# A change to a kernel

A Trainium2 kernel in raw Bass. Each change is traced through the code before it is run; then its result is given, and at the end why.

## The inputs

From the reference program:

~~~python
kernel_name = 'mk_gnn_resnorm_d4_gnn_r16_e42ae9'
~~~

The reference program's inputs, by name, type and shape:

~~~text
x: float32 [6250, 128]
src: int32 [100000]
dst: int32 [100000]
edge_attr_4: float32 [100000, 4]
edge_attr_8: float32 [100000, 8]
node_vec1: float32 [6250, 1]
L0_gnn_w_lin1_s: float32 [32, 32]
L0_gnn_w_lin1_v: float32 [32, 32]
L0_gnn_fc_w1: float32 [8, 64]
L0_gnn_fc_w2: float32 [64, 128]
L0_gnn_w_lin2_s: float32 [64, 32]
L0_gnn_w_lin2_v: float32 [64, 32]
L1_gnn_W0: float32 [128, 256]
L1_gnn_b0: float32 [256]
L1_gnn_W1: float32 [256, 256]
L1_gnn_b1: float32 [256]
L1_gnn_W2: float32 [256, 256]
L1_gnn_b2: float32 [256]
L1_gnn_W3: float32 [256, 128]
L1_gnn_b3: float32 [128]
L1_gnn_a0: float32 [1]
L1_gnn_a1: float32 [1]
L1_gnn_a2: float32 [1]
L1_gnn_g0: float32 [256]
L1_gnn_beta0: float32 [256]
L1_gnn_g1: float32 [256]
L1_gnn_beta1: float32 [256]
L1_gnn_g2: float32 [256]
L1_gnn_beta2: float32 [256]
L2_gnn_W_self: float32 [128, 128]
L2_gnn_b_self: float32 [128]
L2_gnn_W_neigh: float32 [128, 128]
L2_gnn_b_neigh: float32 [128]
L3_gnn_W_src: float32 [128, 128]
L3_gnn_W_dst: float32 [128, 128]
L3_gnn_att_src: float32 [2, 64]
L3_gnn_att_dst: float32 [2, 64]
L3_gnn_bias: float32 [128]
L3_gnn_prelu_w: float32 [128]
~~~

## The kernel

This version passes the check below. Parts that the changes do not touch are left out, as marked.

~~~python
import numpy as np
import concourse.bass as bass
from concourse import mybir
from contextlib import ExitStack
F32 = mybir.dt.float32
I32 = mybir.dt.int32
F16 = mybir.dt.float16
U32 = mybir.dt.uint32
ALU = mybir.AluOpType
ACT = mybir.ActivationFunctionType
AX = mybir.AxisListType
P = 128
# ... lines 13 to 23 left out
G8 = 8
NG = 104
RING = 4
NCH = NG * G8
assert NCH >= (TC * P + NB * (P - 1)) // P
SCG = TC // G8
# ... lines 30 to 44 left out
        self.sem, self.n = sem, 0
class Steps:
    def __init__(self, eng, count):
        self.eng, self.c, self.turn, self.per, self.k = eng, count, None, 0, 0
    def loop(self, turn, per):
        self.turn, self.per, self.k = turn, per, 0
# ... lines 51 to 54 left out
    def __call__(self, ins):
        ins.then_inc(self.c.sem, 1)
        if self.turn is None:
# ... lines 58 to 61 left out
    def reached(self):
        return self.c.n if self.turn is None else self.turn * self.per + (self.c.n + self.k)
    def wait(self, but=0):
        self.eng.wait_ge(self.c.sem, self.reached() - but)
class Chip:
    def __init__(self, nc, ctx):
        self.nc, self.ctx = nc, ctx
        sb = self.sb
        self.ps = ctx.enter_context(nc.psum_tensor("ps", [P, 8, 512], F32))
# ... lines 71 to 86 left out
        self.hot = sb("hot", [P, 2, G8, P])
        self.pay = sb("pay", [P, 2, G8, PW])
        self.iota_c = self.hot[0:64, 0, :, :].rearrange("p j n -> p (j n)")[:, 0:NCH]
        sem = self.sem
# ... lines 91 to 101 left out
        self.mm = sem("chunk_multiplied")
        self.added = sem("chunk_added")
# ... lines 104 to 160 left out
def sort_dve(c, s, dve, k, banks):
# ... lines 162 to 166 left out
    value, ones, total = in_banks(banks[2]), c.ps[:, banks[1], 0:1], in_banks(banks[1])
# ... lines 168 to 208 left out
    st(dve.tensor_scalar(s.ci[:, :], c.ps[:, banks[0], 0:NB], float(P - 1), None, ALU.add)).wait()
# ... lines 210 to 215 left out
    st(dve.tensor_tensor(base[:, :], s.exc[:, :], c.ps[:, banks[1], 0:NB], ALU.add)).wait()
# ... lines 217 to 219 left out
    st(dve.tensor_copy(s.end_t[0:NB, :], c.ps[0:NB, banks[2], 0:1])).wait()
# ... lines 221 to 223 left out
    for i, bank in enumerate((banks[3], banks[0])):
        st(dve.tensor_copy(c.bin_of[k][0:1, i * (NCH // 2):(i + 1) * (NCH // 2)], c.ps[0:1, bank, 0:NCH // 2]))
# ... lines 226 to 256 left out
def sort_pe(c, s, pe, banks):
    pe.wait_ge(s.counted.sem, s.counted.n + 1)
    pe.matmul(c.ps[:, banks[0], 0:NB], c.ones[:, :], s.cnt[:, :], start=True, stop=True)
    pe.matmul(c.ps[:, banks[1], 0:NB], c.upper[:, :], s.cnt[:, :], start=True, stop=True).then_inc(s.summed.sem, 1)
    pe.wait_ge(s.ended.sem, s.ended.n + 1)
    pe.transpose(c.ps[0:NB, banks[2], 0:P], s.inc[:, :], c.ident[:, :]).then_inc(s.turned.sem, 1)
    pe.wait_ge(s.passed.sem, s.passed.n + 1)
    half = NCH // 2
    for i, bank in enumerate((banks[3], banks[0])):
        last = pe.matmul(c.ps[0:1, bank, 0:half], c.ones[0:NT, 0:1], s.past[0:NT, i * half:(i + 1) * half],
# ... lines 267 to 271 left out
def fields(c, s, dve, index, place, of_index, of_place):
# ... lines 273 to 275 left out
    st(dve.tensor_copy(of_place, s.lof[place])).wait()
# ... lines 277 to 365 left out
def groups(eng, total, body, ahead=0, per=2):
# ... lines 367 to 369 left out
    with eng.Fori(1, turns - (ahead > 0)) as i:
        for h in range(per):
            body(i, h)
    if ahead:
# ... lines 374 to 379 left out
def after(i, h, by=1, per=2):
    if h + by < per:
        return i, h + by
    return None if isinstance(i, int) and i == NG // per - 1 else (i + 1, h + by - per)
def first(i):
    return isinstance(i, int) and i == 0
# ... lines 386 to 389 left out
def scatter_dst(c, A, s):
    nc = c.nc
    m = s.m
    n0 = SCG // 2
    def all_groups(eng, body):
        groups(eng, SCG, lambda i, h: body(i, h, G8))
        body(n0, 0, G8)
        body(n0, 1, REST)
    with nc.Block() as block:
        @block.sync
        def _(sp):
            def load(i, h, n):
                q = 2 * i + h
                width = G8 * P if n == G8 else E - SCG * G8 * P
                if not first(i):
# ... lines 405 to 408 left out
        def _(pe):
            def mlp(i, h, n):
                q = 2 * i + h
                pe.wait_ge(m.ea[h].sem, i * 16 + (m.ea[h].n + 16))
                for b in range(2):
                    w = min(512, n * P - 512 * b)
                    if not (first(i) and h == 0):
# ... lines 416 to 418 left out
                for b in range(2):
                    pe.wait_ge(m.silu.sem, q * 2 + (m.silu.n + b + 1))
                    if not (first(i) and h == 0):
# ... lines 422 to 428 left out
            with pe.Fori(SCG // 4, n0) as i:
                mlp(i, 0, G8)
                mlp(i, 1, G8)
            mlp(n0, 0, G8)
            mlp(n0, 1, REST)
# ... lines 434 to 440 left out
            st(dve.tensor_scalar(s.vsrc, s.vsrc, 1.0, None, ALU.add))
        @block.scalar
        def _(act):
            def payload(i, h, n):
                q = 2 * i + h
                for b in range(2):
                    w = min(512, n * P - 512 * b)
                    act.wait_ge(m.h_mm.sem, q * 2 + (m.h_mm.n + b + 1))
                    if not (first(i) and h == 0):
                        act.wait_ge(m.w_mm.sem, q * 2 + (m.w_mm.n + b - 1))
                    nc.scalar.activation(s.hid[:, b, 0:w], c.ps[0:64, b, 0:w], ACT.Silu).then_inc(m.silu.sem, 1)
                if not first(i):
                    act.wait_ge(m.sc[h].sem, i * (16 * G8) + m.sc[h].n)
                nc.scalar.activation(c.pay[:, h, 0:n, EV:EV + 5], s.fld[:, at(q, G8, 0, n), 1:6], ACT.Copy)
                for b in range(2):
                    k = min(4, n - 4 * b)
                    act.wait_ge(m.w_mm.sem, q * 2 + (m.w_mm.n + b + 1))
                    w4 = c.ps[:, 2 + b, :].rearrange("p (j a t u) -> p j a t u", j=4, a=2, t=2)
                    to = c.pay[:, h, 4 * b:4 * b + k, 0:P].rearrange("p j (a t u) -> p j a t u", a=2, t=2)
                    nc.scalar.activation(to[:, :, :, 1, :], w4[:, 0:k, :, 1, :], ACT.Copy)
                    for j in range(k):
                        last = nc.scalar.activation(to[:, j, :, 0, :], w4[:, j, :, 0, :], ACT.Copy,
                                                    scale=s.attr[:, at(q, G8, 4 * b + j, 1), 0])
                    last.then_inc(m.copied.sem, 1)
            act.wait_ge(s.prefilled.sem, s.prefilled.n)
            act.wait_ge(s.attr_loaded.sem, s.attr_loaded.n)
            all_groups(act, payload)
        @block.gpsimd
        def _(pool):
            pool.wait_ge(s.prefilled.sem, s.prefilled.n)
            for q in range(SCG + 1):
                c.hold(pool, m.copied, m.copied.n + 2 * q + 2)
                for j in range(G8 if q < SCG else REST):
                    t = q * G8 + j
                    pool.indirect_dma_start(s.dst_rows, bass.IndirectOffsetOnAxis(ap=s.pos_i[:, t:t + 1], axis=0),
                                            c.pay[:, q % 2, j, :], None).then_inc(m.sc[q % 2].sem, 16)
            pool.wait_ge(m.sc[0].sem, m.sc[0].n + 16 * G8 * (n0 + 1))
            pool.wait_ge(m.sc[1].sem, m.sc[1].n + 16 * (G8 * n0 + REST))
    for x in (m.h_mm, m.silu, m.w_mm, m.copied):
        x.n += 2 * (SCG + 1)
    m.ea[0].n += 16 * (n0 + 1)
    m.ea[1].n += 16 * (n0 + 1)
    end_sort(s)
    m.sc[0].n += 16 * G8 * (n0 + 1)
    m.sc[1].n += 16 * (G8 * n0 + REST)
def keep_src(c, s):
    nc = c.nc
    with nc.Block() as block:
        @block.vector
        def _(dve):
            st = Steps(dve, c.dve)
            st(dve.tensor_copy(s.kept_place, s.pos["src"]))
            st(dve.tensor_copy(s.kept_value, s.vsrc))
def split_src(c, s, dve):
    st = Steps(dve, c.dve)
    st(dve.memset(s.columns[:, :, TC:NCH], 0.0))
    for i, kept in enumerate((s.kept_place, s.kept_value)):
        st(dve.tensor_copy(s.col_i, kept)).wait()
        st(dve.tensor_scalar(s.col_h, s.col_i, 10, None, ALU.arith_shift_right)).wait()
        st(dve.tensor_scalar(s.col_i, s.col_i, 1023, None, ALU.bitwise_and)).wait()
        st(dve.tensor_copy(s.columns[:, 2 * i, 0:TC], s.col_h))
        st(dve.tensor_copy(s.columns[:, 2 * i + 1, 0:TC], s.col_i)).wait()
def join_src(c, s, dve):
    v, st = c.nc.vector, Steps(dve, c.dve)
    st(v.tensor_copy(s.sum_i, s.sums[:, 1, :])).wait()
    st(v.tensor_scalar(s.sum_h, s.sum_i, 8, None, ALU.arith_shift_right))
    st(v.tensor_scalar(s.sum_i, s.sum_i, 255, None, ALU.bitwise_and)).wait()
    st(v.tensor_copy(s.sums[:, 1, :], s.sum_h))
    st(v.tensor_scalar(c.lo["src"][:, :], s.sum_i, -1.0, None, ALU.add)).wait()
    st(v.scalar_tensor_tensor(c.idx["src"][:, :], s.sums[:, 0, :], 4.0, s.sums[:, 1, :], ALU.mult, ALU.add))
def load_bins(c, eng, k, q):
    _, vals = c.nc.values_load_multi_w_load_instructions(
        c.bin_of[k][0:1, at(q, G8, 0, G8)], engines=[eng], min_val=0, max_val=NB - 1,
        skip_runtime_bounds_check_because="the sort makes them from 0 to NB - 1")
    return vals
PLACES = 3
def lay_places(c, act, bank=PLACES):
    act.activation(c.ps[:, bank, 0:P], c.iota[:, :], ACT.Copy).then_inc(c.places_laid.sem, 1)
def wait_places(c, dve):
    dve.wait_ge(c.places_laid.sem, c.places_laid.n + 1)
# ... lines 521 to 528 stand in the diff
    c.nc.vector.tensor_tensor(to, to, product, ALU.add).then_inc(c.added.sem, 1)
def end_pass(c, per):
    c.mm.n += NCH
    c.added.n += NCH
    c.hot_ready.n += NG
    c.places_laid.n += 1
    for g in c.gathered[0:per]:
        g.n += 16 * NCH // per
def messages(c, s, table):
    nc = c.nc
    m = s.m
    rows3 = s.all_rows.rearrange("(p j) w -> p j w", p=P)
    rows_of = lambda r: ring_rows(c, r, D)
    ahead = 3
    bank = lambda q, j: (q * G8 + j) % ahead
    scaled_in = lambda b, t, j: c.ps[:, 4 + 2 * b:6 + 2 * b, (j % 4) * 3 * MUL:(j % 4 + 1) * 3 * MUL] if t is None else \
        c.ps[:, 4 + 2 * b + t, 0:4 * 3 * MUL].rearrange("p (j a u) -> p j a u", j=4, a=3)
    plain_in = lambda b: c.ps[:, 4 + 2 * b:6 + 2 * b, 4 * 3 * MUL:4 * 4 * MUL].rearrange("p t (j u) -> p t j u", j=4)
    with nc.Block() as block:
        @block.sync
        def _(sp):
            def load(i, r):
                q = RING * i + r
                if not first(i):
                    c.hold(sp, c.mm, q * G8 + (c.mm.n - (RING - 1) * G8))
                    sp.wait_ge(m.kept.sem, q + (m.kept.n - RING + 1))
                sp.dma_start(s.pay4[:, r, :, :], rows3[:, at(q, G8, 0, G8), :]).then_inc(m.pay[r].sem, 16)
            written_out(NG, load, RING)
        @block.scalar
        def _(act):
            def indices(i, r):
                q = RING * i + r
                act.wait_ge(m.pay[r].sem, i * 16 + (m.pay[r].n + 16))
                nc.scalar.activation(c.idx["dst"][:, at(q, G8, 0, G8)], s.pay4[:, r, :, SRC],
                                     ACT.Copy).then_inc(c.idx_ready.sem, 1)
                nc.scalar.activation(c.lo["dst"][:, at(q, G8, 0, G8)], s.pay4[:, r, :, LO],
                                     ACT.Copy).then_inc(m.kept.sem, 1)
            def scaled(i, r):
                q = RING * i + r
                if after(i, r, 2, RING):
                    indices(*after(i, r, 2, RING))
                act.wait_ge(m.pay[r].sem, i * 16 + (m.pay[r].n + 16))
                for j in range(G8):
                    if j % 4 == 0 and q:
                        act.wait_ge(m.prod.sem, m.prod.n + q * 2 + j // 4 - 1)
                    if j % 4 == 0:
                        w02 = s.pay4[:, r, j:j + 4, 0:P].rearrange("p j (t u) -> p t j u", t=4)[:, 0:4:2, :, :]
                        for t in range(2):
                            nc.scalar.activation(plain_in(j // 4)[:, t, :, :], w02[:, t, :, :], ACT.Copy)
                    w13 = s.pay4[:, r, j, 0:P].rearrange("p (t u) -> p t u", t=4)[:, 1:4:2, :]
                    for a in range(3):
                        to = scaled_in(j // 4, None, j)[:, :, a * MUL:(a + 1) * MUL]
                        last = nc.scalar.activation(to, w13, ACT.Copy,
                                                    scale=s.pay4[:, r, j, EV + a:EV + a + 1])
                    if j % 4 == 3:
                        last.then_inc(m.scaled.sem, 1)
            lay_places(c, nc.scalar)
            indices(0, 0)
            indices(0, 1)
            written_out(NG, scaled, RING)
        @block.gpsimd
        def _(pool):
            def ready(q):
                c.hold(pool, c.idx_ready, c.idx_ready.n + q + 1)
                if q >= RING:
                    c.hold(pool, m.prod, m.prod.n + 2 * (q - RING + 1))
            gather(c, pool, "dst", table, lambda q, j: rows_of(q % RING)[:, j, :], ready)
        @block.vector
        def _(dve):
            def hot(i, r):
                q = RING * i + r
                dve.wait_ge(m.pay[r].sem, i * 16 + (m.pay[r].n + 16))
                if not (first(i) and r < 2):
                    dve.wait_ge(c.mm.sem, q * G8 + (c.mm.n - G8))
                one_hot(c, r % 2, s.pay4[:, r, :, LO:LO + 1])
            def products(i, r, b, step):
                q = RING * i + r
                js = slice(4 * b, 4 * b + 4)
                w = plain_in(b)
                g = rows_of(r)[:, js, :].rearrange("p j (t u) -> p j t u", t=4)
                if step == 0:
                    if b == 0:
                        dve.wait_ge(c.gathered[r].sem, i * (16 * G8) + (c.gathered[r].n + 16 * G8))
                    if not (first(i) and r == 0):
                        dve.wait_ge(c.mm.sem, q * G8 + (c.mm.n + 4 * b + 4 - G8))
                    dve.wait_ge(m.scaled.sem, q * 2 + (m.scaled.n + b + 1))
                    if not (first(q) and b == 0):
                        dve.wait_ge(m.prod.sem, q * 2 + (m.prod.n + b))
                    nc.vector.tensor_tensor(s.dot, scaled_in(b, 1, 0), g[:, :, 1:4, :],
                                            ALU.mult).then_inc(m.dotted.sem, 1)
                elif step == 1:
                    nc.vector.tensor_tensor(s.prod4[:, js, 0, MUL:2 * MUL], w[:, 0, :, :], g[:, :, 0, :], ALU.mult)
                elif step == 2:
                    nc.vector.tensor_tensor(s.prod4[:, js, 1:4, 0:MUL], scaled_in(b, 0, 0),
                                            g[:, :, 0:1, :].broadcast_to([P, 4, 3, MUL]), ALU.mult)
                elif step == 3:
                    nc.vector.tensor_tensor(s.prod4[:, js, 1:4, MUL:2 * MUL],
                                            w[:, 1, :, :].unsqueeze(2).broadcast_to([P, 4, 3, MUL]), g[:, :, 1:4, :], ALU.mult)
                else:
                    dve.wait_ge(m.dotted.sem, q * 2 + (m.dotted.n + b + 1))
                    nc.vector.tensor_reduce(s.prod4[:, js, 0, 0:MUL], s.dot.rearrange("p j a u -> p j u a"),
                                            AX.X, ALU.add).then_inc(m.prod.sem, 1)
            def reduce(i, r):
                q = RING * i + r
                bins = load_bins(c, mybir.EngineType.DVE, "dst", q)
                products(i, r, 1, 0)
                for j in range(4):
                    add_chunk(c, dve, q, j, bins[j], AU, c.ps[:, bank(q, j):bank(q, j) + 1, 0:AU])
                    products(i, r, 1, j + 1)
                if after(i, r, 1, RING):
                    hot(*after(i, r, 1, RING))
                    products(*after(i, r, 1, RING), 0, 0)
                for j in range(4, G8):
                    add_chunk(c, dve, q, j, bins[j], AU, c.ps[:, bank(q, j):bank(q, j) + 1, 0:AU])
                    if after(i, r, 1, RING):
                        products(*after(i, r, 1, RING), 0, j - 3)
            wait_places(c, dve)
            hot(0, 0)
            for step in range(5):
                products(0, 0, 0, step)
            written_out(NG, reduce, RING)
        @block.tensor
        def _(pe):
            def product(i, r):
                q = RING * i + r
                pe.wait_ge(c.hot_ready.sem, q + (c.hot_ready.n + 1))
                for j in range(G8):
                    if j % 4 == 0:
                        pe.wait_ge(m.prod.sem, q * 2 + (m.prod.n + j // 4 + 1))
                    if q or j >= ahead:
                        pe.wait_ge(c.added.sem, q * G8 + (c.added.n + j - ahead + 1))
                    pe.matmul(c.ps[:, bank(q, j), 0:AU], c.hot[:, r % 2, j, :],
                              s.prod[:, j, 0:AU], start=True, stop=True).then_inc(c.mm.sem, 1)
            written_out(NG, product, RING)
    end_pass(c, RING)
    c.idx_ready.n += NG
    for p in m.pay:
        p.n += 16 * (NG // RING)
    m.kept.n += NG
    for x in (m.prod, m.scaled, m.dotted):
        x.n += 2 * NG
def ring_rows(c, r, width):
    return c.rows[:, r % 2, :, (r // 2) * width:(r // 2 + 1) * width]
def gather(c, pool, k, table, to, ready, size=G8, per=RING):
    for q in range(NCH // size):
        ready(q)
        for j in range(size):
            t = q * size + j
            pool.indirect_dma_start(to(q, j), None, table,
                                    bass.IndirectOffsetOnAxis(ap=c.idx[k][:, t:t + 1], axis=0)
                                    ).then_inc(c.gathered[q % per].sem, 16)
LAG = 2
OWN = 132
def row_of(c, s, r, j, used):
    if used <= GW // 2:
        return c.rows[:, r % 2, j, (r // 2) * (GW // 2):(r // 2) * (GW // 2) + used]
    if r < 2:
        return c.rows[:, r, j, 0:used]
    more = c.pay[:, :, :, :].rearrange("p h j w -> p (h j w)") if r == 2 else \
        s.hot_v[:, :, :, :].rearrange("p j a n -> p (j a n)")
    return more[:, j * HID:j * HID + used]
def aggregate(c, s, k, table, width, used, columns=(0, 0), before=None, bins=None):
    nc = c.nc
    n0, per = columns
# ... lines 693 to 700 stand in the diff
        def _(act):
            def value(q, r, j):
                t, z = q * per + j, (r * per + j) % 4
                act.wait_ge(m.column.sem, t + (m.column.n + 1))
                if not (isinstance(q, int) and t < 4):
                    act.wait_ge(m.placed.sem, t + (m.placed.n - 3))
                for i in range(2):
                    last = nc.scalar.activation(s.row_val[:, z, i, :], s.row_hot[:, z, :], ACT.Copy,
                                                scale=s.columns[:, 2 + i, at(q, per, n0 + j, 1)])
                last.then_inc(m.valued.sem, 1)
            def body(i, r):
                for j in range(per):
                    value(RING * i + r, r, j)
            lay_places(c, nc.scalar)
            if bins is not None:
                for k in range(NT):
                    act.wait_ge(m.turned.sem, m.turned.n + k + 1)
                    if k >= 4:
                        act.wait_ge(m.multiplied.sem, m.multiplied.n + k - 3)
                    nc.scalar.activation(s.ut4[:, k % 4, 0:P], c.ps[:, 4 + k % 2, 0:P], ACT.Copy).then_inc(m.back.sem, 1)
            if per:
                written_out(NG, body, RING)
            if per and last_:
                act.wait_ge(m.placed.sem, m.placed.n + NG * per)
                for i in range(2):
                    for b in range(2):
                        last = nc.scalar.activation(s.sums[:, i, b * half:(b + 1) * half],
                                                    c.ps[:, 4 + 2 * i + b, 0:half], ACT.Copy)
                last.then_inc(m.evicted.sem, 1)
        @block.gpsimd
        def _(pool):
            def ready(q):
                if q >= 2 * RING:
                    c.hold(pool, c.mm, c.mm.n + (q - 2 * RING + 1) * half_group)
            to = lambda q, j: row_of(c, s, q // 2 % RING, (q % 2) * half_group + j, used)[:, 0:width]
            gather(c, pool, k, table, to, ready, half_group, 2 * RING)
        @block.vector
        def _(dve):
            if before:
                before(dve)
            def column(q, r, j):
                t, z = q * per + j, (r * per + j) % 4
                if not (isinstance(q, int) and t < 4):
                    dve.wait_ge(m.placed.sem, t + (m.placed.n - 3))
                nc.vector.tensor_scalar(s.col_hot[:, z, :], s.wide, s.columns[:, 1, at(q, per, n0 + j, 1)], None,
                                        ALU.is_equal)
                nc.vector.tensor_scalar(s.row_hot[:, z, :], s.narrow, s.columns[:, 0, at(q, per, n0 + j, 1)], None,
                                        ALU.is_equal).then_inc(m.column.sem, 1)
            def hot(i, r):
                q = RING * i + r
                if not (first(i) and r < 2):
                    dve.wait_ge(c.mm.sem, q * G8 + (c.mm.n - G8))
                one_hot(c, r % 2, c.lo[k][:, at(q, G8, 0, G8)].unsqueeze(2))
            def own(k):
                dve.wait_ge(m.multiplied.sem, m.multiplied.n + k + 1)
                nc.vector.tensor_tensor(c.acc[:, k, OWN:OWN + D], c.ps[:, 6 + k % 2, 0:D], s.bself[:, :],
                                        ALU.add).then_inc(m.taken.sem, 1)
            def penalties():
                st = Steps(dve, c.dve)
                dve.wait_ge(m.sent.sem, m.sent.n + 32)
                st(nc.vector.tensor_copy(s.bin_all[:, :], s.bin_i[:, :]))
                st(nc.vector.memset(s.new_bin[:, :], 1.0)).wait()
                st(nc.vector.tensor_tensor(s.new_bin[:, 1:NCH], s.bin_all[:, 1:NCH], s.bin_all[:, 0:NCH - 1],
                                           ALU.not_equal)).wait()
                st(nc.vector.tensor_scalar(s.new_bin[:, :], s.new_bin[:, :], NEG, None, ALU.mult))
            def reduce(i, r):
                q = RING * i + r
                numbers = load_bins(c, mybir.EngineType.DVE, k, q)
# ... lines 769 to 775 stand in the diff
                    own(q // 2 - 1)
                if bins is not None and q == 9:
                    penalties()
            wait_places(c, dve)
            hot(0, 0)
            written_out(NG, reduce, RING)
        @block.tensor
        def _(pe):
            def place(t, r, opens=False, ends=False):
                pe.wait_ge(m.valued.sem, t + (m.valued.n + 1))
                for i in range(2):
                    for b in range(2):
                        last = pe.matmul(c.ps[:, 4 + 2 * i + b, 0:half], s.row_val[:, r, i, :],
                                         s.col_hot[:, r, b * half:(b + 1) * half], start=opens, stop=ends)
                last.then_inc(m.placed.sem, 1)
            def turn(k):
                if k >= 2:
                    pe.wait_ge(m.back.sem, m.back.n + k - 1)
                pe.transpose(c.ps[:, 4 + k % 2, 0:P], c.x[:, k, :], c.ident[:, :]).then_inc(m.turned.sem, 1)
            def multiply(k):
                pe.wait_ge(m.back.sem, m.back.n + k + 1)
                if k >= 2:
                    pe.wait_ge(m.taken.sem, m.taken.n + k - 1)
                pe.matmul(c.ps[:, 6 + k % 2, 0:D], s.ut4[:, k % 4, 0:P], s.wself[:, :], start=True,
                          stop=True).then_inc(m.multiplied.sem, 1)
            def product(i, r):
                q = RING * i + r
                if bins is not None and q < 2 * NT:
                    turn(q // 2) if q % 2 == 0 else multiply(q // 2)
                pe.wait_ge(c.hot_ready.sem, q + (c.hot_ready.n + 1))
                for j in range(G8):
# ... lines 807 to 823 stand in the diff
                sp.dma_start(bins, c.bin_of["dst"][:, :]).then_inc(m.sent.sem, 16)
                sp.wait_ge(m.sent.sem, m.sent.n + 16)
                sp.dma_start(s.bin_i[:, :], bins[0, :].partition_broadcast(P)).then_inc(m.sent.sem, 16)
                sp.wait_ge(m.sent.sem, m.sent.n + 32)
    end_pass(c, 2 * RING)
    if bins is not None:
        for x in (m.turned, m.back, m.multiplied, m.taken):
            x.n += NT
        m.sent.n += 32
    if per:
        for x in (m.column, m.valued, m.placed):
            x.n += NG * per
        m.evicted.n += last_
def node_product(c, s, feed, parts, part_width, products, steps, take):
    nc = c.nc
    m = s.m
    def tiles_of(eng, body):
        body(0)
        with eng.Fori(1, NB // 2 - 1) as i:
            body(i)
        body(NB // 2 - 1)
    last_ = lambda i: isinstance(i, int) and i == NB // 2 - 1
    with nc.Block() as block:
        @block.scalar
        def _(act):
            def fill(k, slot, free):
                if free:
                    act.wait_ge(m.turned.sem, k + (m.turned.n - 1))
                feed(k, slot).then_inc(m.fed.sem, 1)
            def body(i):
                if first(i):
                    fill(0, 0, False)
                    fill(1, 1, False)
                for slot in range(2):
                    k = 2 * i + slot
                    act.wait_ge(m.turned.sem, k + (m.turned.n + 1))
                    if not first(i):
                        act.wait_ge(m.multiplied.sem, k + (m.multiplied.n - 1))
                    nc.scalar.activation(s.ut[0:part_width, slot, 0:parts * P], c.ps[0:part_width, slot, 0:parts * P],
                                         ACT.Copy).then_inc(m.back.sem, 1)
                    if not last_(i):
                        fill(k + 2, slot, True)
            tiles_of(act, body)
        @block.tensor
        def _(pe):
            def turn(k, slot, free):
                if free:
                    pe.wait_ge(m.back.sem, k + (m.back.n - 1))
                c.hold(pe, m.fed, k + (m.fed.n + 1))
                for a in range(parts):
                    last = pe.transpose(c.ps[0:part_width, slot, a * P:(a + 1) * P],
                                        s.u[:, slot, a * part_width:(a + 1) * part_width], c.ident[:, :])
                last.then_inc(m.turned.sem, 1)
            def body(i):
                if first(i):
                    turn(0, 0, False)
                for slot in range(2):
                    k = 2 * i + slot
                    if not (last_(i) and slot == 1):
                        turn(k + 1, 1 - slot, not (first(i) and slot == 0))
                    pe.wait_ge(m.back.sem, k + (m.back.n + 1))
                    if not first(i):
                        pe.wait_ge(m.taken.sem, k + (m.taken.n - 1))
                    for a, w, lo, hi, start, stop in products:
                        last = pe.matmul(c.ps[:, 2 + slot, lo:hi], s.ut[0:part_width, slot, a * P:(a + 1) * P], w,
                                         start=start, stop=stop)
                    last.then_inc(m.multiplied.sem, 1)
            tiles_of(pe, body)
        @block.vector
        def _(dve):
            st = Steps(dve, c.dve)
            def body(i):
                st.loop(i, 2 * steps)
                for slot in range(2):
                    k = 2 * i + slot
                    dve.wait_ge(m.multiplied.sem, k + (m.multiplied.n + 1))
                    take(st, k, 2 + slot).then_inc(m.taken.sem, 1)
                assert st.k == st.per, (st.k, st.per)
            tiles_of(dve, body)
            st.end(NB // 2)
# ... lines 904 to 927 left out
def root(c, s, to, src, bias, width=None):
# ... lines 929 to 946 left out
def normalise(c, s, self_term=False, clear=False, table=None, out=None):
    nc = c.nc
    root(c, s, c.rstd[:, :], c.mv[:, :, 1], c.eps[:, 0:1], D)
    with nc.Block() as block:
# ... lines 951 to 964 left out
        def _(sp):
            for g in range(NSEG):
                sp.wait_ge(s.m.part.sem, s.m.part.n + g + 1)
                src = seg(c.acc, g)[:, :, 0:D] if self_term else seg(c.x, g)
                if out is None:
# ... lines 970 to 977 left out
            sp.wait_ge(c.store.sem, c.store.n + 16 * (NSEG + (out is not None)))
    s.m.part.n += NSEG
    c.store.n += 16 * (NSEG + (out is not None))
# ... lines 981 to 1008 left out
def turn_tiles(c, s, pe, of, parts, weights, width, slots, apart=False):
# ... lines 1010 to 1035 left out
def cut_moments(c, s, st, g, width, sign=1.0):
# ... lines 1037 to 1169 left out
def message_glue(c, s, table):
# ... lines 1171 to 1173 left out
    with nc.Block() as block:
# ... lines 1175 to 1195 left out
        def _(dve):
# ... lines 1197 to 1209 left out
            for k in range(NT):
# ... lines 1211 to 1214 left out
                bank = 2 + k % 2
                dve.wait_ge(m.multiplied.sem, m.multiplied.n + k + 1)
                v.tensor_tensor(node(k)[:, 0:MUL], node(k)[:, 0:MUL], c.ps[:, bank, 0:MUL], ALU.add)
                vec = node(k)[:, MUL:D].rearrange("p (u i) -> p i u", i=3)
                v.tensor_tensor(vec, vec, c.ps[:, bank, MUL:D].rearrange("p (i u) -> p i u", i=3),
# ... lines 1220 to 1340 left out
    width = D + HEADS
# ... lines 1342 to 1565 left out
def attend(c, s, table):
# ... lines 1567 to 1569 left out
    width = HEADS * HW
    half = NCH // 2
    places = 7
    bank = lambda j: (5, 6, 4)[j % 3]
    listed_in = lambda a, b: (6, 4, 0, 1)[2 * a + b]
    weight8 = c.ps[:, 4, 64:64 + HEADS * G8].rearrange("p (j a) -> p j a", j=G8)
    nxt = lambda i, r, by=1: after(i, r, by, RING)
    hot_of = lambda r: c.hot[:, r, :, :] if r < 2 else s.hot_more[:, r - 2, :, :]
    heads = lambda ap: ap.rearrange("p j (h u) -> p j h u", h=HEADS)
    with nc.Block() as block:
        @block.scalar
        def _(act):
            def masked(i, r, b):
# ... lines 1583 to 1589 left out
                if not first(q):
# ... lines 1591 to 1630 left out
            written_out(NG, body, RING)
# ... lines 1632 to 1638 left out
        def _(dve):
            st = Steps(dve, c.dve)
            def hot(i, r):
                q = RING * i + r
                if not first(i):
                    dve.wait_ge(c.mm.sem, q * G8 + (c.mm.n - (RING - 1) * G8))
# ... lines 1645 to 1657 left out
            def running_max(i, r, step):
# ... lines 1659 to 1662 left out
                if step == 0:
# ... lines 1664 to 1667 left out
                elif step == 1:
# ... lines 1669 to 1671 left out
                elif step == 2:
                    st(nc.vector.tensor_tensor(ou[:, 0], ou[:, 0], ad, ALU.add))
                elif step == 3:
                    st(nc.vector.scalar_tensor_tensor(ou, ou, SLOPE, ou, ALU.mult, ALU.max))
                else:
                    st(nc.vector.tensor_copy(s.nt8[:, :, 2:4], ou[:, 1]))
                    if not first(q):
# ... lines 1679 to 1697 left out
            def add(q, r, j, bin_):
                if j == 0:
                    dve.wait_ge(m.factored.sem, q + (m.factored.n + 1))
                dve.wait_ge(c.mm.sem, q * G8 + (c.mm.n + j + 1))
                for a in range(HEADS):
                    if not (first(q) and j == 0):
                        dve.wait_ge(c.added.sem, q * 2 * G8 + (c.added.n + 2 * j + a - 1))
                    to = c.acc[:, bass.ds(bin_, 1), a * HW:(a + 1) * HW].rearrange("p n u -> p (n u)")
                    nc.vector.scalar_tensor_tensor(to, to, s.factor[:, r % 2, j, a:a + 1],
                                                   c.ps[:, bank(j), a * HW:(a + 1) * HW],
                                                   ALU.mult, ALU.add).then_inc(c.added.sem, 1)
            def body(i, r):
# ... lines 1710 to 1712 left out
                if nxt(i, r, 2):
                    hot(*nxt(i, r, 2))
# ... lines 1715 to 1720 left out
                bins = load_bins(c, mybir.EngineType.DVE, "dst", q)
                for j in range(G8):
                    if nxt(i, r) and j < 5:
                        running_max(*nxt(i, r), j)
                    add(q, r, j, bins[j])
            wait_places(c, dve)
            hot(0, 0)
# ... lines 1728 to 1733 left out
            for step in range(5):
                running_max(0, 0, step)
            hot(0, 1)
            written_out(NG, body, RING)
            assert st.k == 11 * RING - 8
            st.c.n += (NG // RING) * 11 * RING - 8
        @block.tensor
        def _(pe):
            def turn(i, r, j):
                q = RING * i + r
                if j == 0:
                    pe.wait_ge(c.hot_ready.sem, q + (c.hot_ready.n + 1))
                    if not first(q):
# ... lines 1747 to 1751 left out
            def flip(i, r):
                q = RING * i + r
                for b in range(4):
                    pe.wait_ge(m.scaled.sem, q * 4 + (m.scaled.n + b + 1))
                    if not (first(q) and b < 2):
# ... lines 1757 to 1770 left out
            def product(i, r):
# ... lines 1772 to 1776 left out
                for j in range(G8):
                    before = j - 3 if j >= 3 else (-2, -1, -3)[j]
                    if q or before >= 0:
                        pe.wait_ge(c.added.sem, q * 2 * G8 + (c.added.n + 2 * before + 2))
                    pe.matmul(c.ps[:, bank(j), 0:width], hot_of(r)[:, j, :], s.wt[:, j, :],
                              start=True, stop=True).then_inc(c.mm.sem, 1)
                    if nxt(i, r, 2):
                        turn(*nxt(i, r, 2), j)
                if nxt(i, r):
                    pe.wait_ge(c.added.sem, q * 2 * G8 + (c.added.n + 2 * 5 + 2))
# ... lines 1787 to 1802 left out
            written_out(NG, product, RING)
# ... lines 1804 to 1806 left out
    c.added.n += NCH
    for x in (m.turned, m.back):
        x.n += 2 * NG
    for x in (m.scaled, m.flipped, m.reduced):
        x.n += 4 * NG
    for x in (m.looked, m.scored, m.powered, m.kept, m.weighted, m.masked, m.maxed, m.factored):
        x.n += NG
# ... lines 1814 to 1849 left out
def gnn(nc, A, out, upto=None):
    with ExitStack() as ctx:
# ... lines 1852 to 1856 left out
        def lay(width, dt=F32):
            a = flat[:, at_[0]:at_[0] + width]
            at_[0] += width
            return a if dt is F32 else a.bitcast(dt)
# ... lines 1861 to 1883 left out
        s.past = c.hot[0:64, 1, :, :].rearrange("p j n -> p (j n)")[:, 0:NCH]
# ... lines 1885 to 2039 left out
        s.bins = nc.dram_tensor("bins_of_chunks", (1, NCH), I32, kind="Internal").ap()
        run(c, A, s, out, (t0, t1, t2, t3, t4, t5, t6), upto)
def run(c, A, s, out, tables, upto):
    nc = c.nc
    t0, t1, t2, t3, t4, t5, t6 = tables
    ps, acc, x = c.ps, c.acc, c.x
# ... lines 2046 to 2071 left out
    aggregate(c, s, "dst", t2, HID, HID, (NG * 4, 2))
    conv_glue(c, s, 1, 2, t3, 2)
    aggregate(c, s, "dst", t3, HID, HID, (NG * 6, 2))
# ... lines 2075 to 2085 left out
    aggregate(c, s, "src", t5, D, D + 1, bins=s.bins)
# ... lines 2087 to 2119 left out
~~~

## The check

Each version is built for the chip and then run in the instruction-level simulator with its race detector on. The run must end, and the outputs must be finite and agree with the reference within bounds. A version can fail by a data race, a semaphore race, a deadlock, NaN or inf, wrong values, a read of memory that it has not written, or a refusal by the build. The simulator fills memory that was never written with NaN and refuses most reads of bytes that still belong to an earlier tile.

## Change 1, to the kernel above

~~~diff
--- before.py
+++ after.py
@@ -521,8 +521,9 @@
 def one_hot(c, h, places):
     c.nc.vector.tensor_tensor(c.hot[:, h, :, :], c.ps[:, PLACES, 0:P].unsqueeze(1).broadcast_to([P, G8, P]),
                               places.broadcast_to([P, G8, P]), ALU.is_equal).then_inc(c.hot_ready.sem, 1)
-def add_chunk(c, dve, q, j, bin_, width, product):
-    dve.wait_ge(c.mm.sem, q * G8 + (c.mm.n + j + 1))
+def add_chunk(c, dve, q, j, bin_, width, product, by=1):
+    if j % by == 0:
+        dve.wait_ge(c.mm.sem, q * G8 + (c.mm.n + j + by))
     if not (first(q) and j == 0):
         dve.wait_ge(c.added.sem, q * G8 + (c.added.n + j))
     to = c.acc[:, bass.ds(bin_, 1), 0:width]
@@ -693,8 +694,12 @@
     half, half_group = NCH // 2, G8 // 2
     m = s.m
     step = G8 // per if per else 0
-    ahead = 3
-    bank = lambda q, j: (q * G8 + j) % ahead
+    banks = (0, 1, 2) if per or bins is not None else (0, 1, 2, 4, 5, 6)
+    ahead = 2 * len(banks)
+    def product_of(q, j):
+        t = (q * G8 + j) % ahead
+        return c.ps[:, banks[t // 2]:banks[t // 2] + 1, t % 2 * used:(t % 2 + 1) * used]
+    lag = 3 if per == 4 else LAG
     last_ = n0 + per * NG == NCH
     with nc.Block() as block:
         @block.scalar
@@ -769,7 +774,7 @@
                 for j in range(G8):
                     if per and j % step == 0:
                         column(q, r, j // step)
-                    add_chunk(c, dve, q, j, numbers[j], used, c.ps[:, bank(q, j):bank(q, j) + 1, 0:used])
+                    add_chunk(c, dve, q, j, numbers[j], used, product_of(q, j), 2)
                     if j == half_group - 1 and after(i, r, 1, RING):
                         hot(*after(i, r, 1, RING))
                 if bins is not None and q % 2 == 0 and 2 <= q < 2 * NT + 2:
@@ -807,17 +812,17 @@
                     if j % half_group == 0:
                         landed = c.gathered[2 * r + j // half_group]
                         pe.wait_ge(landed.sem, i * (16 * half_group) + (landed.n + 16 * half_group))
-                    if not (first(q) and j < ahead):
-                        pe.wait_ge(c.added.sem, q * G8 + (c.added.n + j - ahead + 1))
-                    pe.matmul(c.ps[:, bank(q, j), 0:used], c.hot[:, r % 2, j, :], row_of(c, s, r, j, used),
+                    if j % 2 == 0 and q * G8 + j >= ahead:
+                        pe.wait_ge(c.added.sem, q * G8 + (c.added.n + j - ahead + 2))
+                    pe.matmul(product_of(q, j)[:, 0, :], c.hot[:, r % 2, j, :], row_of(c, s, r, j, used),
                               start=True, stop=True).then_inc(c.mm.sem, 1)
-                    if per and j % step == step - 1 and not (first(q) and j // step < LAG):
-                        place(q * per + (j // step - LAG), (r * per + j // step - LAG) % 4,
-                              opens=first(q) and j // step == LAG and n0 == 0)
+                    t = q * per + j // step - lag if per else -1
+                    if t >= 0 and j % step == step - 1:
+                        place(t, t % 4, opens=t == 0 and n0 == 0)
             written_out(NG, product, RING)
             if per:
-                for z in range(LAG):
-                    place(NG * per - LAG + z, (RING * per + z - LAG) % 4, ends=last_ and z == LAG - 1)
+                for t in range(NG * per - lag, NG * per):
+                    place(t, t % 4, ends=last_ and t == NG * per - 1)
         @block.sync
         def _(sp):
             if bins is not None:
~~~

### Trace

1. The diff, in order.
 - `add_chunk` gains `by=1`. The wait on `c.mm` is now taken only when `j % by == 0`, for the value `j + by`.
 - `aggregate` sets up `banks`, either (0,1,2) or (0,1,2,4,5,6). `ahead` is 6 or 12, `product_of` puts two products in each PSUM bank, and `lag` is 3 when `per == 4`.
 - The DVE add reads `product_of(q, j)` with `by=2`.
 - The PE waits on `c.added` only at even j, and its matmul writes `product_of(q, j)[:, 0, :]`.
 - `place` is called with `t` and slot `t % 4`, and the tail covers the last `lag` tiles.

2. `messages` calls `add_chunk` without `by`. With 1, `j % 1 == 0` always holds and the value is `q*8 + mm.n + j + 1`, as before. That caller is unchanged.

3. Does the index work in Python? `banks[t // 2]` needs an integer q. The same body already runs `if bins is not None and q % 2 == 0 and 2 <= q`, and `q < 2 * NT`, as Python conditions under `written_out`. The body of `written_out` is left out, but these conditions call for plain integers. With per 0, `t` is -1 by the conditional, so `j // step` and `j % step` are never evaluated with step 0. No use of the removed `bank` is left in `aggregate`.

4. Widths: the printed calls use `used = HID` and `D + 1`. `plain_in` ends at 4*4*MUL inside a 512-column bank, and D is 4*MUL, so D is at most 128 and D+1 at most 129. A pair then takes 258 columns. HID's value is left out. `row_of` lays 8 rows of HID in `c.pay`, which holds 16*PW floats, so HID is at most 2*PW. A HID of 256 fills exactly columns 0:256 and 256:512, which is one 2 KiB bank. Nothing printed shows a larger HID. The operand shape stays [P,1,used] for the add and [P,used] for the matmul.

5. Could the second matmul of a pair damage the first? Both have `start=True`. The Trainium skill's PSUM page says that `first_mm` clears the written bits of the whole bank but not its data. Each product is a closed group that nothing accumulates onto later, so the first product's values stay. The open accumulation of `place` is in banks 4 to 7, which products avoid when `per` is nonzero.

6. Can DVE read a bank while PE writes its other half? Take ahead 6. Chunks 0,1 are in bank 0, 2,3 in bank 1, 4,5 in bank 2, and 6,7 in bank 0 again.
 - DVE at j=0 waits for mm 2, so both halves are written before the first read. At j=1 it needs no new wait, since the earlier one stands before it on the same engine.
 - PE at j=6 waits for added `0 + 6 - 6 + 2 = 2`, so both reads of bank 0 are complete. Chunk 7 follows on PE under the same wait.
 - Middle, q=50, j=2: chunk 402, 402 % 6 = 0, bank 0. PE waits for 398, which covers chunks 396 and 397, the earlier pair in bank 0. DVE waits for mm 404 before reading.
 - Last: chunks 830, 831 have t = 2, 3, bank 1. PE waits for 826, covering 824 and 825, also bank 1. DVE waits for 832, the total of mm.
 Since 8 and 6 are even, pairs never straddle a bank or a group.

7. Ahead 12, with per 0 and no bins: chunk 12 returns to bank 0 and waits for added 2. Chunk 6 is in bank 4. ACT does only `lay_places` into bank 3 here, `place` does not run, and `turn` and `multiply` do not run. Could this pass destroy the sums in banks 4 to 6 between placing passes? The printed placing passes are `(NG*4, 2)` then `(NG*6, 2)`, with only `conv_glue` between them. The last has 6*104 + 2*104 = 832, so `last_` holds and ACT evicts to `s.sums` inside that block. The first placing pass must cover 0 to 4*NG, but the calls before it are left out. From the printed order a per-0 pass after eviction touches nothing live.

8. With bins, products stay in 0,1,2, `turn` uses 4,5 and `multiply` 6,7. These sets are disjoint, and one-hot reads bank 3.

9. Does the larger lag deadlock for per 4? Step is 2.
 - `place(0)` comes after matmul 7 (t = 3 - 3). Columns 0 to 3 need no placed wait, so DVE reaches column 4 at q=1, j=0.
 - Column 4 waits for placed 1. DVE has done the adds up to 7, so matmul 7 is complete and PE goes straight to `place(0)`. That needs valued 1, which follows column 0.
 - In general column t waits for places 0 to t-4. Place t-4 follows matmul 2t-1, whose add precedes column t on DVE. Matmul 2t-1 needs only added 2t-6. No cycle forms, though there is no slack beyond this.
 - A lag of 4 would delay the needed place past matmul 2t+1, but 3 is what is written.

10. For per 2 the step is 4 and lag 2. Column t waits for place t-4, issued after matmul 4(t-2)+3, well before. Does DVE's pair wait hold PE? At j=2 DVE needs mm 4, and PE's chunk 3 stands ahead only of `place(t-lag)`, whose column is older. At j=6, mm 8 likewise.

11. Hot buffers: `hot(q+1)` is issued after add 3 of q and waits for mm `q*8`, which are all of the earlier groups, so the slot shared with q-1 is free. PE waits for `hot_ready` q+2 before group q+1, and DVE meanwhile needs nothing of that group. The adds 4 to 7 need at most mm 8 of group q, so both advance.

12. Slots: formerly `(r*per + j//step - LAG) % 4`. RING*per is 16 or 8, a multiple of 4, so `t % 4` is the same slot as in `column` and `value`. `opens` falls on t=0 with n0=0. The loop ends at place `NG*per - 1 - lag` and the tail places the rest, 413 to 415 for per 4 and 206, 207 for per 2. The total is NG*per, matching `m.placed.n` and the eviction wait. `ends` falls on the final tile.

13. Semaphore totals: mm still rises once per matmul and added once per add, so `end_pass` and the gather's `hold` on mm stay exact. Each semaphore has one incrementing engine. `own` at q=2 still waits for `multiply(0)`, issued by PE at the start of group 1. Its own waits concern `back` and `taken`, which the diff leaves alone.

14. Weighing: the riskiest new access is DVE reading one half of a bank that PE fills in pairs. It is closed by the wait for `j + by` and by `c.added.n + j - ahead + 2`. The tight placement lag closes on matmul 2t-1 preceding column t. What remains is unseen: HID above 256, or a per-0 pass between placements. The printed lines point to a pass.

Verdict before the run: it passes the check (chance of passing: 87 in 100).

### Result

The version passed the check. It also gave the right result on a Trainium2 chip.

## Why change 1 passed

A near version failed with a data race:

~~~text
PsumBankConflict: PSUM bank conflict (core 0): DVE READ(ps) and the earlier PE WRITE(ps) both use PSUM bank 0, partitions 0-31, and nothing orders them: the earlier instruction is PE instruction #2120 and engine DVE is only synchronized with PE instructions through #2117.
Prior Instruction I-41692 :  PE Matmult out=[dt.float32@ps_set+128:[[4096, 128], [1, 128]]] in=[dt.float32@rows_set+780:[[4160, 128], [1, 128]], dt.float32@hot_set+384:[[2048, 128], [1, 128]]] start_tensor_calc=True stop_tensor_calc=True tile_size=(128, 128) tile_position=(0, 0)  update:S[chunk_multiplied]++1
[cut]
~~~

From that version to this one:

~~~diff
--- before.py
+++ after.py
@@ -522,6 +522,7 @@
     c.nc.vector.tensor_tensor(c.hot[:, h, :, :], c.ps[:, PLACES, 0:P].unsqueeze(1).broadcast_to([P, G8, P]),
                               places.broadcast_to([P, G8, P]), ALU.is_equal).then_inc(c.hot_ready.sem, 1)
-def add_chunk(c, dve, q, j, bin_, width, product):
-    dve.wait_ge(c.mm.sem, q * G8 + (c.mm.n + j + 1))
+def add_chunk(c, dve, q, j, bin_, width, product, by=1):
+    if j % by == 0:
+        dve.wait_ge(c.mm.sem, q * G8 + (c.mm.n + j + by))
     if not (first(q) and j == 0):
         dve.wait_ge(c.added.sem, q * G8 + (c.added.n + j))
@@ -694,9 +695,9 @@
     m = s.m
     step = G8 // per if per else 0
-    side = 512 // used
-    ahead = 3 * side
+    banks = (0, 1, 2) if per or bins is not None else (0, 1, 2, 4, 5, 6)
+    ahead = 2 * len(banks)
     def product_of(q, j):
         t = (q * G8 + j) % ahead
-        return c.ps[:, t % 3:t % 3 + 1, t // 3 * used:(t // 3 + 1) * used]
+        return c.ps[:, banks[t // 2]:banks[t // 2] + 1, t % 2 * used:(t % 2 + 1) * used]
     lag = 3 if per == 4 else LAG
     last_ = n0 + per * NG == NCH
@@ -774,5 +775,5 @@
                     if per and j % step == 0:
                         column(q, r, j // step)
-                    add_chunk(c, dve, q, j, numbers[j], used, product_of(q, j))
+                    add_chunk(c, dve, q, j, numbers[j], used, product_of(q, j), 2)
                     if j == half_group - 1 and after(i, r, 1, RING):
                         hot(*after(i, r, 1, RING))
@@ -812,6 +813,6 @@
                         landed = c.gathered[2 * r + j // half_group]
                         pe.wait_ge(landed.sem, i * (16 * half_group) + (landed.n + 16 * half_group))
-                    if q * G8 + j >= ahead:
-                        pe.wait_ge(c.added.sem, q * G8 + (c.added.n + j - ahead + 1))
+                    if j % 2 == 0 and q * G8 + j >= ahead:
+                        pe.wait_ge(c.added.sem, q * G8 + (c.added.n + j - ahead + 2))
                     pe.matmul(product_of(q, j)[:, 0, :], c.hot[:, r % 2, j, :], row_of(c, s, r, j, used),
                               start=True, stop=True).then_inc(c.mm.sem, 1)
~~~

The easiest break was two engines meeting in one PSUM bank. In the near version `t % 3` chose the bank and `t // 3 * used` the slice. The message's output at `ps_set+128`, 128 wide, gives used = 128, so `side` was 4 and `ahead` 12. The operands `rows_set+780` and `hot_set+384` both point to j = 3, so this is likely chunk 3 in bank 0, beside chunk 0. PE had no `added` wait for it, because 3 is below 12. DVE's wait for chunk 0 asked only for `mm` 1, which fits #2117 against #2120, three apart.

This version puts neighbours together with `banks[t // 2]`. `dve.wait_ge(c.mm.sem, q * G8 + (c.mm.n + j + by))` makes both writes complete before either read. On reuse, PE waits at even j for `j - ahead + 2`, so both old reads are over: chunk 6 waits for `added` 2.

The rule is in the message and on the Trainium skill's PSUM page: accesses by two engines to one bank and quadrant must be ordered, even at disjoint columns.

The trace in hindsight. The forecast was right, and step 6 decided it.

Step 4, "lays 8 rows of HID in `c.pay`", holds only where `used` is above `GW // 2` and `r == 2`. The message does not test it: `rows_set+780` with partition stride 4160 gives GW = 260, so width 128 meets `used <= GW // 2` and lies in `c.rows`, and no printed line shows that this pass has width HID.

Step 9, "there is no slack beyond this", is false. With lag 4, place t-4 would follow matmul 2t+1, which needs only `added` 2t-4, already reached at column t (not run).

Step 4's bound on HID and step 7's order of passes rested on left-out lines. The message gives width 128 for the failing pass, so its pair takes 256 columns. The simulator pass and the right result on the chip settle both doubts for this kernel.

To carry over. When a change packs several matmul outputs into one PSUM bank, check that the reader's wait covers every write to that bank, and that the writer's wait on reuse covers every read of it, whichever columns each takes.
